# A change to a kernel

A Trainium2 kernel in raw Bass. Each change is traced through the code before it is run; then its result is given, and at the end why.

## The inputs

From the reference program:

~~~python
kernel_name = 'mk_early_fusion_embed_d2_tok_img768_r4_225593'
~~~

The reference program's inputs, by name, type and shape:

~~~text
x: float32 [32, 3, 64, 64]
x_txt: int32 [32, 32]
L0_tok_gamma: float32 [3840]
L0_tok_beta: float32 [3840]
L0_tok_W1: float32 [3840, 384]
L0_tok_b1: float32 [384]
L0_tok_W2: float32 [384, 192]
L0_tok_b2: float32 [192]
L0_txt_basin_coords: float32 [32000, 64]
L0_txt_proj_w: float32 [192, 64]
L0_txt_norm_w: float32 [192]
L0_attn_qkv_w: float32 [576, 192]
L0_attn_qkv_b: float32 [576]
L0_attn_proj_w: float32 [192, 192]
L0_attn_proj_b: float32 [192]
L0_attn_scale: float32 []
L0_attn_riem_scale: float32 []
L0_attn_grass_scale: float32 []
L0_attn_conv_w: float32 [12, 36]
L0_attn_conv_b: float32 [12]
L0_attn_bn_gamma: float32 [12]
L0_attn_bn_beta: float32 [12]
L0_attn_bn_mean: float32 [12]
L0_attn_bn_var: float32 [12]
L0_ffn_f_know: float32 [128, 192, 128]
L0_ffn_r_know: float32 [128, 128, 192]
L0_ffn_W_fk: float32 [192, 64]
L0_ffn_b_fk: float32 [64]
L0_ffn_W_rk: float32 [192, 64]
L0_ffn_b_rk: float32 [64]
L0_ffn_emb_fk: float32 [128, 64]
L0_ffn_emb_rk: float32 [128, 64]
L1_attn_proj_w: float32 [192, 192]
L1_attn_proj_b: float32 [192]
L1_ffn_phi: float32 [192, 64, 1]
L1_ffn_scale: float32 [1]
L1_ffn_w1: float32 [64, 192, 768]
L1_ffn_b1: float32 [64, 768]
L1_ffn_w2: float32 [64, 768, 192]
L1_ffn_b2: float32 [64, 192]
~~~

## The kernel

This version passes the check below. Parts that the changes do not touch are left out, as marked.

~~~python
from contextlib import ExitStack
import numpy as np
import concourse.bass as bass
from concourse import mybir
F32 = mybir.dt.float32
I32 = mybir.dt.int32
U32 = mybir.dt.uint32
ALU = mybir.AluOpType
ACT = mybir.ActivationFunctionType
X = mybir.AxisListType.X
B = 32
SEQ = 48
PATCHES, TEXT = 16, 32
TOK = B * SEQ
D = 192
HALF = 96
PAIR = 2 * SEQ
PAIRS = B // 2
HEADS, HD = 12, 16
# ... lines 20 to 26 left out
VOCAB, BASIN = 32000, 64
RCH = SEQ // 8
NEUR = 128
RANK = 128
TOPK = 4
FT = TOK // 128
SLOT = 32
BLOCKS = 224
EPT = 4
TILES, BPT = 4, 128 // SLOT
GROUPS_OF_SLOTS = BLOCKS // (TILES * BPT)
# ... lines 38 to 40 left out
SLOTS, SHID = 64, 768
HCH = SHID // 128
class Steps:
    def __init__(self, eng, sem, base=0, turn=None, per=0):
        self.eng, self.sem, self.n, self.base, self.turn, self.per = eng, sem, 0, base, turn, per
    def value(self, n):
        return self.base + n if self.turn is None else self.turn * self.per + (self.base + n)
    def then(self, ins):
        self.mark(ins)
        self.eng.wait_ge(self.sem, self.value(self.n))
# ... lines 51 to 53 left out
    def wait(self):
        self.eng.wait_ge(self.sem, self.value(self.n))
def embed(nc, t, h_tok, gathered):
    with ExitStack() as ctx:
        def sb(name, shape, dt=F32):
            return ctx.enter_context(nc.sbuf_tensor(name, shape, dt))
        def pb(name, shape, dt=F32):
            return ctx.enter_context(nc.psum_tensor(name, shape, dt))
        phase = Phase(nc, ctx)
        sem = phase.sem
# ... lines 64 to 80 left out
        ident = sb("ident", [128, 128])
# ... lines 82 to 85 left out
        rows = sb("rows", [128, 8, BASIN])
# ... lines 87 to 97 left out
        PIECES = ((0, 5), (5, 10), (10, 20), (20, 30))
        w1_in = [sem(f"w1_in{i}") for i in range(len(PIECES))]
# ... lines 100 to 117 left out
        def _(sp):
            sp.dma_start(gb[:], t["gb"]).then_inc(gb_in, 16)
            for i, (lo, hi) in enumerate(PIECES):
                sp.dma_start(w1[:, lo:hi], t["W1"][:, lo:hi]).then_inc(w1_in[i], 16)
# ... lines 122 to 138 left out
        def _(pool):
# ... lines 140 to 145 left out
            nc.gpsimd.memset(ident[:], 0.0).then_inc(consts, 1)
# ... lines 147 to 158 left out
        def _(act):
# ... lines 160 to 171 left out
            for n in range(8):
                if n % 4 == 0:
                    act.wait_ge(txT, n // 4 + 1)
                    nc.scalar.activation(rowsT[:, n // 4, :], psS[0][0:BASIN, :], ACT.Copy).then_inc(txT_sb, 1)
# ... lines 176 to 179 left out
                nc.scalar.activation(txt[:, n, :], psS[1 + n % 3][:, 0:D], ACT.Copy).then_inc(tx_free, 1)
# ... lines 181 to 274 left out
        def _(v):
# ... lines 276 to 283 left out
            def by_gamma(g):
                k = PARTS_OF * g
                own = w1g[:, g, 0, :]
# ... lines 287 to 320 left out
            def at(y, x):
# ... lines 322 to 374 left out
    def sem(self, name):
        self.sems.append(self.ctx.enter_context(self.nc.semaphore(name)))
        return self.sems[-1]
# ... lines 378 to 385 left out
def row_statistics(nc, ch, ln_var, ln_std, h, bn, stats, n=1):
    v = nc.vector
    rows = h.shape[1]
# ... lines 389 to 395 left out
    ch.eng.wait_ge(ln_std, n)
# ... lines 397 to 399 left out
        last = nc.vector.tensor_scalar(out[:, r, :], h[:, r, :], stats[:, 0, r:r + 1], by[:, r:r + 1], ALU.subtract, ALU.mult)
    return last
def prepare(nc, t, keep, h_tok, g_dram, m_dram):
    with ExitStack() as ctx:
        def sb(name, shape, dt=F32):
            return ctx.enter_context(nc.sbuf_tensor(name, shape, dt))
        phase = Phase(nc, ctx)
        sem = phase.sem
        h, xT, qkT, ident = keep["h"], keep["xT"], keep["qkT"], keep["ident"]
# ... lines 409 to 411 left out
        MAT = HD * HD
# ... lines 413 to 415 left out
        def after_grams(mats, *shape):
            nonlocal taken
            taken, lo = taken + mats * MAT, taken
# ... lines 419 to 425 left out
        bqk, bg, bpair, own = sb("bqk", [HALF, 4]), sb("bg", [128, HALF]), sb("bpair", [HALF, 2, 4 * HALF]), sb("own2", [HALF, 2])
        stage = sb("stage", [HALF, STEPS, 2, ROWS, B])
        rows = sb("qkrows", [HALF, 2, 2, 4 * HALF])
        lead = sb("lead", [128, NM, HD, HD])
        G, R = (after_grams(NM, NM, HD, HD) for _ in range(2))
# ... lines 431 to 451 left out
        def blocks_out(eng, first, last):
            eng.wait_ge(g_sb, B)
            for n in range(first, last):
# ... lines 455 to 457 left out
                at = slice(HD * head, HD * head + HD)
                eng.dma_start(g_dram[B * g:B * g + B, GH * qk + m].rearrange("b d j -> d b j"),
                              gram[at, :, oh, at]).then_inc(g_out, 16)
# ... lines 461 to 559 left out
        def _(act):
# ... lines 561 to 566 left out
            for g in range(8):
                half, r = g % 2, g // 2
                act.wait_ge(x_ps, g + 1)
                nc.scalar.activation(xT[:, half, 384 * r:384 * r + 384], ps[g % 4][0:HALF, 0:384],
                                     ACT.Copy).then_inc(x_sb, 1)
            for b in range(B):
                act.wait_ge(g_ps, b + 1)
                nc.scalar.activation(gram[:, b].rearrange("p o d -> p (o d)"), ps[GRAM_BANK[b % 4]][0:HALF, 0:4 * HALF],
                                     ACT.Copy).then_inc(g_sb, 1)
# ... lines 576 to 591 left out
            with act.Fori(0, PAIRS // 2) as i:
                for u in range(2):
                    nc.scalar.activation(xst[:, u], xT[:, :, bass.ds((i * 2 + u) * PAIR, PAIR)],
                                         ACT.Copy).then_inc(xst_sb, 1)
                for u in range(2):
                    act.wait_ge(v_ps, i * 2 + (u + 1))
                    nc.scalar.activation(v_all[:, bass.ds(i * 4 + 2 * u, 2), :],
                                         ps[6 + u][0:SEQ, 0:2 * D].rearrange("p (b d) -> p b d", b=2),
                                         ACT.Copy).then_inc(v_sb, 1)
# ... lines 601 to 690 left out
def attend(nc, t, keep, m_dram, *to_clear):
    with ExitStack() as ctx:
        def sb(name, shape, dt=F32):
            return ctx.enter_context(nc.sbuf_tensor(name, shape, dt))
        phase = Phase(nc, ctx)
        sem = phase.sem
        qkT, v_all, kn4, qn4c, Mbd, ident, oT = (keep[n] for n in ("qkT", "v_all", "kn4", "qn4c", "Mbd", "ident", "oT"))
# ... lines 698 to 702 left out
        QX, GX = ([sb(f"{n}{u}", [HALF, 2, PAIR, HEADS_2]) for u in range(2)] for n in ("QX", "GX"))
# ... lines 704 to 710 left out
        psX = ctx.enter_context(nc.psum_tensor("psX", [128, 2, 512], F32))
        W = RCH * SEQ
        Yv, Tv = psY[0:HALF, :, 0:W], psX[0:SEQ, :, 0:W]
        psA = psY[0:HALF, 1, 0:D].rearrange("p (h n) -> p h n", h=2)
        psO = psX[0:HALF, :, W:W + 2 * PAIR].rearrange("p h (b o n) -> p h b o n", b=2, o=2)
# ... lines 716 to 728 left out
        def _(sp):
# ... lines 730 to 733 left out
            for dram in to_clear:
                rows = dram.rearrange("(p r) d -> p (r d)", p=128)
                for n in range(0, rows.shape[1], CLEAR):
                    sp.dma_start(rows[:, n:n + CLEAR], zeros[:]).then_inc(q["cleared"], 16)
            sp.wait_ge(q["cleared"], 16 * sum(dram.shape[0] * dram.shape[1] // (128 * CLEAR) for dram in to_clear))
# ... lines 739 to 750 left out
        def _(pe):
# ... lines 752 to 761 left out
            def scores(p, kind):
# ... lines 763 to 765 left out
                rows = (QX, GX)[kind][p % 2]
# ... lines 767 to 774 left out
            def mixed(p):
# ... lines 776 to 786 left out
                last.then_inc(q["y_ps"], 1)
            def weights_turned(p, bb):
# ... lines 789 to 792 left out
                else:
                    pe.wait_ge(q["t_sb"], 2 * p + 1)
# ... lines 795 to 797 left out
                last.then_inc(q["t_ps"], 1)
            def values(p):
                pe.wait_ge(q["t_sb"], 2 * p + 2)
                for bb in range(2):
                    by_head = pT[:, bb, :].rearrange("p (n o) -> p o n", o=HEADS)
                    for half in range(2):
                        for two in range(HEADS_2 // 2):
                            o, lo = HEADS_2 * half + 2 * two, HALF * half + 2 * HD * two
# ... lines 806 to 833 left out
        def _(act):
            def squared_scores(p):
# ... lines 836 to 838 left out
                nc.scalar.activation(sq[:], psS[:, 0, :, 0:W], ACT.Square, scale=float(np.sqrt(2.0))).then_inc(q["s_sq"], 1)
            def first_scores(p):
                if p:
                    act.wait_ge(q["y_ps"], p)
                nc.scalar.activation(S[0][:], psS[:, 0, :, 0:W], ACT.Copy).then_inc(q["s_k"], 1)
            def grass_scores(p):
                act.wait_ge(q["s_ps"], p + 1)
                if p:
                    act.wait_ge(q["y_ps"], p)
                nc.scalar.activation(S[2][:], psS[:, 1, :, 0:W], ACT.Square).then_inc(q["s_g"], 1)
            def roots(p):
                act.wait_ge(q["w_sb"], p + 1)
                if p:
                    act.wait_ge(q["y_ps"], p)
                nc.scalar.activation(S[1][:], wq[:], ACT.Sqrt).then_inc(q["s_r"], 1)
            def weights_out(p, bb):
                act.wait_ge(q["t_ps"], 2 * p + bb + 1)
                if p:
                    act.wait_ge(q["o_ps"], p)
                nc.scalar.activation(pT[:, bb, :].rearrange("p (a n) -> p a n", a=2), Tv, ACT.Copy).then_inc(q["t_sb"], 1)
# ... lines 859 to 886 left out
        def _(v):
# ... lines 888 to 905 left out
            def less_max(p):
                v.wait_ge(q["y_ps"], p + 1)
                if p >= 2:
                    v.wait_ge(q["t_ps"], 2 * p - 2)
# ... lines 910 to 971 left out
def scatter(nc, rows, pos, i, bank, slots_in, scat):
    for k in range(TOPK):
        nc.gpsimd.indirect_dma_start(slots_in, bass.IndirectOffsetOnAxis(pos[:, 2 * i + bank, k:k + 1], 0),
                                     rows, None).then_inc(scat, 16)
def route(nc, t, keep, xn_dram, h_dram, x_slots, scat, load_first_static):
    with ExitStack() as ctx:
        def sb(name, shape, dt=F32):
            return ctx.enter_context(nc.sbuf_tensor(name, shape, dt))
        h, xT, oT, ident, projT = keep["h"], keep["xT"], keep["oT"], keep["ident"], keep["projT"]
# ... lines 981 to 988 left out
        upper, iota = sb("upper", [128, 128]), sb("iota", [128, NEUR])
# ... lines 990 to 1000 left out
        same = [sb(f"same{f}", [128, FT, TOPK, TOPK]) for f in banks]
        top, sums, norm = ([sb(f"{n}{f}", [128, FT]) for f in banks] for n in ("top", "sums", "norm"))
# ... lines 1003 to 1009 left out
        def sem(n):
            return phase.sem("rt_" + n)
# ... lines 1012 to 1038 left out
        def _(pe):
# ... lines 1040 to 1074 left out
            def counts(u):
# ... lines 1076 to 1085 left out
                nc.tensor.matmul(ps[4][:, 0:NEUR], nbw[u][:], upper[:], start=True, stop=True).then_inc(st_ps[u], 1)
                ranks(f, 2 * half + 1)
                nc.tensor.matmul(ps[5][:, 2:3], upper[:], nbf[u][:], start=True, stop=False)
                nc.tensor.matmul(ps[5][:, 2:3], ident[:], nbf[u][:], start=False, stop=True).then_inc(en_ps[u], 1)
# ... lines 1090 to 1104 left out
            nc.tensor.transpose(ps[7][:, 0:128], emb2[:].rearrange("p f d -> p (f d)"), ident[:]).then_inc(e_ps, 1)
# ... lines 1106 to 1127 left out
        def _(act):
# ... lines 1129 to 1131 left out
            def deviations(part):
                rows = slice(PAIRS // 2 * part, PAIRS // 2 * (part + 1))
                act.wait_ge(ln_var, part + 1)
                nc.scalar.activation(stats[:, 2, rows], stats[:, 1, rows], ACT.Sqrt, bias=eps[0:HALF]).then_inc(ln_std, 1)
            def turned_out(part):
                for g in range(4 * part, 4 * part + 4):
                    half, r = g % 2, g // 2
                    act.wait_ge(x_ps, g + 1)
                    nc.scalar.activation(xT[:, half, CHUNK * r:CHUNK * r + CHUNK], ps[g % 4][0:HALF, 0:CHUNK],
                                         ACT.Copy).then_inc(x_sb, 1)
# ... lines 1142 to 1145 left out
            def scores_out(f, c):
                act.wait_ge(l_ps[f], c + 1)
                nc.scalar.activation(L[f][:, TPC * c:TPC * c + TPC, :].rearrange("p t e -> p (t e)"),
                                     ps[6 + c % 2][:, 0:CHUNK], ACT.Copy).then_inc(l_sb[f], 1)
# ... lines 1150 to 1152 left out
            nc.scalar.activation(embT[:], ps[7][:, 0:128], ACT.Copy).then_inc(e_sb, 1)
# ... lines 1154 to 1184 left out
        def _(v):
# ... lines 1186 to 1200 left out
            def normed(part):
                rows = slice(PAIRS // 2 * part, PAIRS // 2 * (part + 1))
                row_statistics(nc, ch, ln_var, ln_std, h[:, rows, :], bn[:, rows, :], stats[:, :, rows], part + 1)
                scaled_rows(nc, h[:, rows, :], xn[:, rows, :], stats[:, :, rows], stats[:, 3, rows]).then_inc(xn_set, 1)
# ... lines 1205 to 1230 left out
            def placed(u):
                f, half = divmod(u, 2)
                mine = slice(HT * half, HT * half + HT)
                op.memset(junk[:, 0:1], 0.0).then_inc(cums[u], 1)
                wide = first[:].unsqueeze(1).to_broadcast([128, HT, NEUR])
# ... lines 1236 to 1238 left out
                ch.then(op.tensor_scalar(cnt[u][:], ps[5][:, 0:1], float(SLOT - 1), None, ALU.add))
                ch.then(op.tensor_copy(cnti[u][:, 0:1], cnt[u][:]))
                ch.then(op.tensor_scalar(cnti[u][:, 1:2], cnti[u][:, 0:1], SLOT.bit_length() - 1, None, ALU.arith_shift_right))
                ch.then(op.tensor_copy(nbf[u][:], cnti[u][:, 1:2]))
                ch.then(op.tensor_scalar(nbf[u][:], nbf[u][:], -1.0, 0.0, ALU.add, ALU.max))
                op.tensor_copy(nbw[u][:], nbf[u][:].to_broadcast([128, NEUR])).then_inc(nb[u], 1)
                v.wait_ge(st_ps[u], 1)
                ch.then(op.scalar_tensor_tensor(out=start[u][:], in0=ps[4][:, 0:NEUR], scalar=float(SLOT),
                                                in1=beyond[:, 0:NEUR], op0=ALU.mult, op1=ALU.add))
                for n, c in enumerate((2 * half, 2 * half + 1)):
# ... lines 1249 to 1251 left out
                    ch.mark(op.scalar_tensor_tensor(out=ranked[:], in0=rank, scalar=float(SLOT),
                                                    in1=start[u][:].unsqueeze(1).to_broadcast([128, TPC, NEUR]),
# ... lines 1254 to 1261 left out
                at, tile, tile_rows = posf[f][:, mine, :], tile_f[f][:, mine, :], float(128 * GROUPS_OF_SLOTS)
                ch.then(op.tensor_scalar(at, won[f][:, mine, 0:TOPK], -CHOSEN, None, ALU.add))
                ch.then(op.tensor_scalar(tile, at, tile_rows, None, ALU.is_ge))
                for j in range(2, TILES):
                    ch.then(op.scalar_tensor_tensor(out=tile, in0=at, scalar=j * tile_rows, in1=tile,
                                                    op0=ALU.is_ge, op1=ALU.add))
                ch.then(op.tensor_scalar(at, at, float(TILES), None, ALU.mult))
                ch.then(op.scalar_tensor_tensor(out=at, in0=tile, scalar=1.0 - TILES * tile_rows, in1=at,
                                                op0=ALU.mult, op1=ALU.add))
                op.tensor_copy(by_bank(pos, f)[:, mine], at).then_inc(pos_set[u], 1)
# ... lines 1272 to 1275 left out
            def owners_out(u):
                v.wait_ge(b_ps[u], 1)
                ch.then(op.tensor_scalar(ef[u][:], ps[5][0:1, 128:128 + OVERFLOW], float(NEUR - 1), None, ALU.min))
# ... lines 1279 to 1315 left out
            struck(1, 1)
            owners_out(1)
            placed(2)
            owners(2)
            struck(1, 2)
            struck(1, 3)
            numbered(0)
            owners_out(2)
            placed(3)
            owners(3)
            numbered(1)
            owners_out(3)
            weighted(0)
            weighted(1)
        scope.close()
        phase.clear()
def slot_blocks(g):
    chain = [(j, s, GROUPS_OF_SLOTS * BPT * j + BPT * g + s) for j in range(TILES) for s in range(BPT)]
    fixed = [(j, s, c) for j, s, c in chain if c < NEUR]
    return fixed, [(j, s, c - NEUR) for j, s, c in chain if c >= NEUR]
def static_order():
    return [c for g in range(GROUPS_OF_SLOTS) for _, _, c in slot_blocks(g)[0]]
def fixed_columns(g):
    return sum(len(slot_blocks(a)[0]) for a in range(g)) * D
def load_fixed(eng, src, g, dst, loaded):
    eng.dma_start(dst, src[:, fixed_columns(g):fixed_columns(g + 1)]).then_inc(loaded, 16)
FIXED_AHEAD = 10
def routed(nc, t, keep, scat, gath, fixed_in, x_slots, f_slots, g_slots, r_slots, h_in, h_out, xn_out):
    with ExitStack() as ctx:
        def sb(name, shape, dt=F32):
# ... lines 1346 to 1352 stand in the diff
        pos, w4, eid, ident, xr = (keep[n] for n in ("pos", "w4", "eid", "ident", "rows_in"))
        hf = keep["xT_all"][:, 0:FT * RANK].rearrange("p (t r) -> p t r", t=FT)
        h3 = keep["oT_all"][:, 0:FT * D].rearrange("p (t d) -> p t d", t=FT)
        xb = [keep["h_all"][:, TILES * D * u:TILES * D * (u + 1)] for u in range(ROWBUFS)]
# ... lines 1357 to 1363 stand in the diff
        biasr, eps = sb("biasr", [128, D]), sb("eps", [128, 1])
        xnt = yb_all[:, 0:FT * D].rearrange("p (t d) -> p t d", d=D)
        stats, l2, bn = sb("stats", [128, 4, FT]), sb("l2", [128, 3, FT]), sb("bn", [128, FT, 6])
        psT, psO = ([ctx.enter_context(nc.psum_tensor(f"{n}{p}", [128, 512], F32)) for p in range(4)]
                    for n in ("psT", "psO"))
        phase = Phase(nc, ctx)
        def sem(n):
            return phase.sem("rd_" + n)
        h_ld, h_set, dve, ln_sq, ln_std, unit, u_ps, u_sb, rows_out = (sem(n) for n in (
# ... lines 1373 to 1379 stand in the diff
            part, g = divmod(G, NG)
            return part, part // 2, g
        def fixed(g):
            lo, hi = fixed_columns(g), fixed_columns(g + 1)
            if g < FIXED_AHEAD:
                return keep["fixed"][:, lo:hi]
            return rest[:, lo - fixed_columns(FIXED_AHEAD):hi - fixed_columns(FIXED_AHEAD)]
        def chosen_loads(G):
# ... lines 1388 to 1404 stand in the diff
        @block.gpsimd
        def _(pool):
            for i in range(FIRST_TILES, FT):
                scatter(nc, xr[:, i, :], pos, i, 0, x_slots[i // HT], scat[0][i // HT])
            for part in range(PARTS):
                bank, half = divmod(part, 2)
                stored(pool, part)
                for i in range(HT * half, HT * half + HT):
                    if part and i % TPG == 0:
                        read = TPG * TOPK * (2 * part - 1 + i // TPG % 2)
                        if part < 3:
                            pool.wait_ge(acc, read)
                        else:
                            pool.wait_ge(acc3, read - FT * TOPK)
                    for k in range(TOPK):
                        nc.gpsimd.indirect_dma_start(
                            got[bank][:, i - HT * half, k, :], None, SLOTS_OUT[bank][half],
                            bass.IndirectOffsetOnAxis(pos[:, 2 * i + bank, k:k + 1], 0)).then_inc(gath[bank][i // TPG], 16)
                if bank == 0:
                    for i in range(HT * half, HT * half + HT):
                        if i % TPG == 0:
                            pool.wait_ge(acc, TPG * TOPK * (i // TPG + 1))
                        scatter(nc, hf[:, i, :], pos, i, 1, g_slots[half], scat[1][half])
        @block.sync
        def _(sp):
            def load_x(G):
                part, bank, g = where(G)
                if g == 0:
                    sp.wait_ge(scat[bank][part % 2], 16 * HT * TOPK)
                lo = g * TILES * 128
                sp.dma_start(xb[G % ROWBUFS][:, 0:TILES * W_IN[bank]],
                             SLOTS_IN[bank][part % 2][lo:lo + TILES * 128, :].rearrange(
                                 "(p j) d -> p (j d)", j=TILES)).then_inc(x_ld[G % ROWBUFS], 16)
            for u in range(ROWBUFS):
                load_x(u)
            for G in range(RING):
                load_chosen(sp, G, 0)
            for g in range(FIXED_AHEAD, NG):
                load_fixed(sp, FIXED[0], g, fixed(g), fixed_in[g])
            for G in range(ALL):
                part, bank, g = where(G)
                if g + ROWBUFS < NG:
                    sp.wait_ge(t_ps, 2 * G + 2)
                    load_x(G + ROWBUFS)
                sp.wait_ge(y_ps, 2 * G + 2)
                if part == 1:
                    load_fixed(sp, FIXED[1], g, fixed(g), fixed_in[g])
                if G + RING < ALL:
                    load_chosen(sp, G + RING, 0)
                if NG <= g + ROWBUFS and G + ROWBUFS < ALL:
                    load_x(G + ROWBUFS)
                if G == NG:
                    sp.dma_start(biasr[:], t["second_projb"].partition_broadcast(128)).then_inc(h_ld, 16)
                    sp.dma_start(h3, h_in.rearrange("(t p) d -> p t d", p=128)).then_inc(h_ld, 16)
            sp.wait_ge(unit, GATHERS)
            for rows, dst in ((xnt, xn_out), (h3, h_out)):
                sp.dma_start(dst.rearrange("(t p) d -> p t d", p=128), rows).then_inc(rows_out, 16)
# ... lines 1462 to 1479 stand in the diff
                for i, parts in enumerate((((0, 128, 0, 0), (0, 128, 1, 2)), ((64, 128, 1, 1), (0, 64, 0, 1)))):
                    for s in range(BPT):
                        lo, hi, c, piece = parts[s % 2]
                        at = 128 * c + SLOT * s
                        w = RANK * (3 * ((BPT * tile + s) // 2) + piece)
# ... lines 1485 to 1497 stand in the diff
                    pe.wait_ge(wd_ld[G % RING], 16 * chosen_loads(G))
# ... lines 1499 to 1521 stand in the diff
                pe.wait_ge(unit, g + 1)
                for half in range(2):
                    for i in range(TPG):
                        last = nc.tensor.transpose((psT, psO)[half][g][0:HALF, 128 * i:128 * i + 128],
                                                   xnt[:, TPG * g + i, HALF * half:HALF * half + HALF], ident[:])
                last.then_inc(u_ps, 1)
        @block.scalar
        def _(act):
            def turned_out(n):
# ... lines 1531 to 1544 stand in the diff
                act.wait_ge(y_sb, 2 * G + 2)
                lo = g * TILES * 128
                act.dma_start(SLOTS_OUT[bank][part % 2][lo:lo + TILES * 128, :].rearrange("(p j) n -> p (j n)", j=TILES),
                              yb[G % ROWBUFS][:, 0:TILES * W_OUT[bank]]).then_inc(st[G % ROWBUFS], 16)
                if G + RING < ALL:
                    act.wait_ge(y_ps, 2 * G + 2)
                    load_chosen(act, G + RING, 1)
            for G in range(RING):
                load_chosen(act, G, 1)
            for G in range(ALL):
                if G and G % NG == 0:
                    after(G - 1)
                turned_out(2 * G)
                turned_out(2 * G + 1)
                if G % NG:
                    after(G - 1)
            after(ALL - 1)
            def unit_rows_out(g):
                act.wait_ge(u_ps, g + 1)
                for half in range(2):
                    nc.scalar.activation(keep["xT"][:, half, TPG * 128 * g:TPG * 128 * (g + 1)],
                                         (psT, psO)[half][g][0:HALF, 0:TPG * 128], ACT.Copy).then_inc(u_sb, 1)
            act.wait_ge(h_set, 1)
            for g in range(GATHERS):
                tiles = slice(TPG * g, TPG * (g + 1))
                act.wait_ge(ln_sq, g + 1)
                nc.scalar.activation(l2[:, 1, tiles], stats[:, 1, tiles], ACT.Sqrt, scale=float(D))
                nc.scalar.activation(stats[:, 2, tiles], stats[:, 1, tiles], ACT.Sqrt, bias=eps[:]).then_inc(ln_std, 1)
                if g:
                    unit_rows_out(g - 1)
            unit_rows_out(GATHERS - 1)
        @block.vector
        def _(v):
            op = nc.vector
            def out_rows(n):
                G, h = divmod(n, 2)
                bank = where(G)[1]
                cols = 2 * W_OUT[bank]
                v.wait_ge(y_ps, n + 1)
                if h == 0 and G >= ROWBUFS:
                    v.wait_ge(st[G % ROWBUFS], 16 * (G // ROWBUFS))
                op.tensor_copy(yb[G % ROWBUFS][:, cols * h:cols * h + cols], psO[n % 4][:, 0:cols]).then_inc(y_sb, 1)
            def features_joined(g):
                v.wait_ge(gath[0][g], 16 * TPG * TOPK)
                n = TPG * TOPK * g
                for k in range(TOPK):
                    for i in range(TPG * g, TPG * (g + 1)):
                        w, row = w4[:, 2 * i, k:k + 1], got[0][:, i % HT, k, :]
                        if k:
                            v.wait_ge(acc, n - TPG + 1)
                            op.scalar_tensor_tensor(out=hf[:, i, :], in0=row, scalar=w, in1=hf[:, i, :],
                                                    op0=ALU.mult, op1=ALU.add).then_inc(acc, 1)
                        else:
                            op.tensor_scalar(hf[:, i, :], row, w, None, ALU.mult).then_inc(acc, 1)
                        n += 1
            op.memset(eps[:], LN_EPS)
            for part in range(PARTS):
                for n in range(2 * NG):
                    out_rows(2 * NG * part + n)
# ... lines 1604 to 1611 left out
            for g in range(GATHERS):
                tiles = slice(TPG * g, TPG * (g + 1))
                v.wait_ge(gath[1][g], 16 * TPG * TOPK)
                for k in range(TOPK):
                    for i in range(TPG * g, TPG * (g + 1)):
                        if k:
                            v.wait_ge(acc3, n - TPG + 1)
                        op.scalar_tensor_tensor(out=h3[:, i, :], in0=got[1][:, i % HT, k, :], scalar=w4[:, 2 * i + 1, k:k + 1],
                                                in1=h3[:, i, :], op0=ALU.mult, op1=ALU.add).then_inc(acc3, 1)
                        n += 1
                v.wait_ge(acc3, n)
# ... lines 1623 to 1633 left out
def slots(nc, t, keep, h_dram, xn_dram, y_dram, out):
    with ExitStack() as ctx:
        def sb(name, shape, dt=F32):
            return ctx.enter_context(nc.sbuf_tensor(name + "_s", shape, dt))
        h, xT, ident = keep["h"], keep["xT"], keep["ident"]
# ... lines 1639 to 1644 left out
        own = sb("own", [HALF, 2])
# ... lines 1646 to 1656 left out
        names = ("h_in phi_in c_in xn_in set_up dve p_sq p_ps p_std phin lt_ps lt_sb ln_ps "
                 "ln_sb d_sub d_exp c_sub c_exp d_nrm dt_ps d_sb c_nrm ct_ps ct_sb xs_ps xs_sb h_ps h_sb ht_ps h_pre h_act y_ps y_sb "
# ... lines 1659 to 1662 left out
        top, low, all_ = slice(0, 64), slice(64, 128), slice(0, 128)
        XS = ((0, slice(0, 128), all_, 0), (1, slice(128, D), top, 0), (1, slice(0, 64), low, 1), (2, slice(64, D), all_, 1))
# ... lines 1665 to 1667 left out
        def bank(i, rows, cols):
            return ps[i][0:rows, 0:cols]
        @block.sync
        def _(sp):
            sp.dma_start(phi[:], t["phi"]).then_inc(q["phi_in"], 16)
            sp.dma_start(scl[:], t["phi_scale"].partition_broadcast(HALF)).then_inc(q["phi_in"], 16)
            for dst, src in ((own, "own"), (b1, "slot_b1")):
# ... lines 1675 to 1688 left out
            for j in range(TURNS):
# ... lines 1690 to 1692 left out
                sp.wait_ge(q["y_sb"], j + 1)
# ... lines 1694 to 1700 left out
            for part in range(2):
                rows = slice(PAIRS // 2 * part, PAIRS // 2 * (part + 1))
                sp.wait_ge(q["f_sb"], 4 * part + 4)
                sp.dma_start(out.rearrange("(r b) s d -> (b s) r d", b=2)[:, rows], h[:, rows, :]).then_inc(q["stored"], 16)
# ... lines 1705 to 1710 left out
        def _(pe):
# ... lines 1712 to 1752 left out
            def first(j):
                u = j % WBUFS
                pe.wait_ge(w1_ld[u], 16 * (j // WBUFS + 1))
                for c in range(2):
                    cols = slice(SHID // 2 * c, SHID // 2 * (c + 1))
                    for i in range(EPT // 2):
                        x, at = xsT[:, EPT // 2 * j + i], 2 * B * i
# ... lines 1760 to 1762 left out
                    for i in range(EPT // 2):
                        x, at = xsT[:, EPT // 2 * j + i], 2 * B * i
# ... lines 1765 to 1767 left out
            def turned(j):
                pe.wait_ge(q["h_sb"], j + 1)
                for c in range(HCH):
                    last = nc.tensor.transpose(ps[2 + c // 3][:, 128 * (c % 3):128 * (c % 3) + 128],
                                               hrow[:, c // 3, 128 * (c % 3):128 * (c % 3) + 128], ident[:])
                last.then_inc(q["ht_ps"], 1)
            def second(j):
# ... lines 1775 to 1777 left out
                if j:
                    pe.wait_ge(q["y_sb"], j)
# ... lines 1780 to 1783 left out
                last.then_inc(q["y_ps"], 1)
# ... lines 1785 to 1793 left out
            pe.wait_ge(q["y_sb"], TURNS)
# ... lines 1795 to 1811 left out
        def _(act):
# ... lines 1813 to 1816 left out
            for n in range(3):
                act.wait_ge(q["lt_ps"], n + 1)
                nc.scalar.activation(flat[:, 512 * n:512 * n + 512], bank(5 + n, SLOTS, 512), ACT.Copy).then_inc(q["lt_sb"], 1)
            for g in range(2):
                act.wait_ge(q["ln_ps"], g + 1)
                nc.scalar.activation(C[:, 8 * g:8 * g + 8, :], bank(g, HALF, 512).rearrange("p (r n) -> p r n", r=8),
                                     ACT.Copy).then_inc(q["ln_sb"], 1)
# ... lines 1824 to 1827 left out
            for g in range(2):
                for n, (bank_, cols, rows, _) in enumerate(XS):
                    act.wait_ge(q["xs_ps"], 4 * g + n + 1)
                    nc.scalar.activation(xsT[rows, :, n, :].rearrange("p n b -> p b n")[:, 16 * g:16 * g + 16, :],
                                         ps[2 * bank_ + g][rows, :].rearrange("p (b n) -> p b n", b=16),
                                         ACT.Copy).then_inc(q["xs_sb"], 1)
# ... lines 1834 to 1836 left out
            for g in range(4):
                act.wait_ge(q["ct_ps"], g + 1)
                nc.scalar.activation(CT[:, 4 * g:4 * g + 4, :], bank(4 + g, 128, 384).rearrange("p (r m) -> p r m", r=4),
                                     ACT.Copy).then_inc(q["ct_sb"], 1)
        @block.vector
        def _(v):
# ... lines 1843 to 1878 left out
            for bb in range(2):
                last = op.tensor_scalar(Cp[:, :, bb, :], C[:], own[:, bb:bb + 1], None, ALU.mult)
# ... lines 1881 to 1895 left out
            def result(j):
                v.wait_ge(q["y_ps"], j + 1)
                op.tensor_copy(yall[:, j, :], ps[4][:, 0:D]).then_inc(q["y_sb"], 1)
# ... lines 1899 to 1917 left out
def build(nc, t):
# ... lines 1919 to 1922 left out
    x_slots, f_slots, g_slots, r_slots = ([dram(f"{n}_slots{half}", BLOCKS * SLOT, w) for half in range(2)]
                                          for n, w in (("x", D), ("f", RANK), ("g", RANK), ("r", D)))
    h_tok2, h_tok3, unit_dram = (dram(n, TOK, D) for n in ("h_tok2", "h_tok3", "unit_dram"))
    y_dram = dram("y_dram", SLOTS, B, D)
    with ExitStack() as ctx:
# ... lines 1928 to 1932 left out
        def hold(scope, *tensors):
            for name, shape, dt in tensors:
                keep[name] = scope.enter_context(nc.sbuf_tensor("keep_" + name, shape, dt))
        keep = {}
        hold(ctx, ("h_all", [128, PAIRS * D], F32), ("ident", [128, 128], F32), ("xT_all", [128, 2 * TOK], F32))
        keep["h"] = keep["h_all"][0:HALF].rearrange("p (r d) -> p r d", d=D)
        keep["xT"] = keep["xT_all"][0:HALF].rearrange("p (h n) -> p h n", h=2)
        with ExitStack() as outer:
# ... lines 1941 to 1948 left out
            with ExitStack() as scope:
                hold(scope, ("pos", [128, 2 * FT, TOPK], I32), ("w4", [128, 2 * FT, TOPK], F32), ("eid", [1, 4 * OVERFLOW], I32),
                     ("fixed", [128, fixed_columns(FIXED_AHEAD)], F32))
                keep["rows_in"] = keep["oT_all"][:, 0:FT * D].rearrange("p (t d) -> p t d", t=FT)
                def load_first_static(eng):
                    for g in range(FIXED_AHEAD):
                        load_fixed(eng, t["f_static"], g, keep["fixed"][:, fixed_columns(g):fixed_columns(g + 1)], fixed_in[g])
# ... lines 1956 to 1958 left out
def lay_out(a):
    x = a["x"].reshape(B, 3, 8, 8, 4, 2, 8)
    w1 = a["L0_tok_W1"].reshape(5, 3, 2, 8, 2, 8, HID)
    gb = np.stack([a["L0_tok_gamma"], a["L0_tok_beta"]], -1).reshape(5, 3, 2, 8, 2, 8, 2)
    def features(w):
        w = np.concatenate([w[:3], w[3:, :, :, :, ::-1]])
        w = w.transpose(4, 3, 5, 0, 1, 2, 6).reshape(2, 64, 5, 3, 2, -1)
        near, far = np.stack([w[0, :, 3], w[1, :, 4]]), np.stack([w[0, :, 4], w[1, :, 3]])
        own = w[:, :, 0]
        above, below = w[:, :, 1], w[:, :, 2]
        vert_near = np.stack([above[..., 1, :], below[..., 0, :]], -2)
        vert_far = np.stack([above[..., 0, :], below[..., 1, :]], -2)
        return np.stack([own, vert_near, near, vert_far, far], -2).reshape(128, KCH, -1)
    quads = x.transpose(5, 3, 6, 2, 4, 1, 0).reshape(128, 8, 4, 3, B)
    sides = np.zeros_like(quads)
    sides[0:64, :, 0:3], sides[64:128, :, 1:4] = quads[0:64, :, 1:4], quads[64:128, :, 0:3]
    out = {
        "x_quads": quads,
        "x_sides": sides,
        "W1": features(w1),
        "gb": features(gb),
        "gsel": (np.arange(128)[:, None] % 32 == np.arange(2)).astype(np.float32),
        "b1": a["L0_tok_b1"].reshape(3, 128).T,
        "W2": a["L0_tok_W2"].reshape(3, 128, D).transpose(1, 0, 2),
        "b2": a["L0_tok_b2"],
        "text_ids": a["x_txt"].reshape(8, 128).T,
        "basin": a["L0_txt_basin_coords"],
        "txt_projT": a["L0_txt_proj_w"].T,
        "txt_norm": a["L0_txt_norm_w"],
    }
    qk = a["L0_attn_qkv_w"][:2 * D].reshape(2, GROUPS, GH * HD, 2, HALF)
    qkb = a["L0_attn_qkv_b"][:2 * D].reshape(2, GROUPS, GH * HD)
    qk_pair = np.zeros((HALF, 2, 2 * D), np.float32)
    qk_pair[0:SEQ, 0] = a["L0_attn_qkv_b"][:2 * D]
    qk_pair[SEQ:, 1] = a["L0_attn_qkv_b"][:2 * D]
    out |= {
        "bqk_pair": qk_pair,
        "ident": np.eye(128, dtype=np.float32),
        "wqk": a["L0_attn_qkv_w"][:2 * D].T.reshape(2, HALF, 2 * D).transpose(1, 0, 2),
        "bqk": a["L0_attn_qkv_b"][:2 * D].reshape(4, HALF).T,
        "wqk_groups": qk.transpose(4, 3, 1, 0, 2).reshape(HALF, 2, GROUPS, HALF),
        "bqk_groups": np.repeat(qkb.transpose(1, 0, 2).reshape(GROUPS, HALF), B, axis=0),
    }
    d96, d128 = np.arange(HALF), np.arange(128)
    row, head = d128 % 64 // HEADS_2, d128 % 64 % HEADS_2
    used = d128 % 64 < SEQ
    conv = a["L0_attn_conv_w"].reshape(HEADS, 3, 2, HEADS_2)
    mix = np.zeros((128, 3, 8, HEADS), np.float32)
# ... lines 2007 to 2013 stand in the diff
        "rowmask": ((row[:, None] == np.arange(8)) & used[:, None]).astype(np.float32),
        "mask6": (d96[:, None] // HD == np.arange(HEADS_2)).astype(np.float32),
        "wv": a["L0_attn_qkv_w"][2 * D:].T.reshape(2, HALF, D).transpose(1, 0, 2),
        "bv": a["L0_attn_qkv_b"][2 * D:].reshape(2, HALF).T,
        "parity": (d96[:, None] // HD % 2 == np.arange(2)).astype(np.float32),
        "mix": mix.reshape(128, 3, HALF),
        "bncol": np.tile(np.stack(bn, -1), (8, 1)),
        "bnrow": np.tile(np.stack([a["L0_attn_bn_gamma"], a["L0_attn_bn_var"]]), (1, 8)),
        "attn_projT": a["L0_attn_proj_w"].T.reshape(2, HALF, D).transpose(1, 0, 2),
        "attn_projb": a["L0_attn_proj_b"],
        "Wf": np.concatenate([a["L0_ffn_W_fk"], a["L0_ffn_W_rk"]], 1).reshape(2, HALF, 128).transpose(1, 0, 2),
        "bf": np.concatenate([a["L0_ffn_b_fk"], a["L0_ffn_b_rk"]]).reshape(128, 1),
        "emb": np.stack([a["L0_ffn_emb_fk"], a["L0_ffn_emb_rk"]], 1),
        "upper": np.triu(np.ones((128, 128), np.float32), 1),
        "iota": np.tile(np.arange(NEUR, dtype=np.float32), (128, 1)),
        "first": np.tile(np.arange(0, NEUR * SLOT, SLOT, dtype=np.float32), (128, 1)),
        "beyond": np.tile(np.arange((NEUR - 1) * SLOT, -SLOT, -SLOT, dtype=np.float32), (128, 2)),
        "own": (np.arange(HALF)[:, None] // SEQ == np.arange(2)).astype(np.float32),
        "second_projb": a["L1_attn_proj_b"],
        "phi": a["L1_ffn_phi"].reshape(2, HALF, SLOTS).transpose(1, 0, 2),
        "phi_scale": a["L1_ffn_scale"],
        "slot_w1": a["L1_ffn_w1"].reshape(16, 2, 3, 128, SHID).transpose(0, 3, 1, 2, 4).reshape(16, 128, 6 * SHID),
        "slot_w2": a["L1_ffn_w2"].reshape(16, EPT, HCH, 128, D).transpose(0, 3, 1, 2, 4).reshape(16, 128, EPT * HCH * D),
        "slot_b1": a["L1_ffn_b1"].reshape(SLOTS, HCH, 128).transpose(2, 0, 1),
        "slot_b2": a["L1_ffn_b2"],
        "f_know": features_by_expert,
        "r_know": a["L0_ffn_r_know"],
        "f_static": np.stack([pairs[:, 0, 0:128], np.concatenate([pairs[:, 1, 0:64], pairs[:, 0, 128:]], 1), pairs[:, 1, 64:]], 1)
        .transpose(2, 0, 1, 3).reshape(128, NEUR // 2 * 3 * RANK),
        "r_static": a["L0_ffn_r_know"][static_order()].transpose(1, 0, 2).reshape(RANK, NEUR * D),
        "scales": np.stack([a["L0_attn_scale"], a["L0_attn_riem_scale"], a["L0_attn_grass_scale"]]),
    }
    return {n: np.ascontiguousarray(v) for n, v in out.items()}
def kernel(**inputs):
# ... lines 2048 to 2050 left out
    arrays = {"in_" + n: v for n, v in lay_out({n: np.asarray(v) for n, v in inputs.items()}).items()}
# ... lines 2052 to 2057 left out
~~~

## The check

Each version is built for the chip and then run in the instruction-level simulator with its race detector on. The run must end, and the outputs must be finite and agree with the reference within bounds. A version can fail by a data race, a semaphore race, a deadlock, NaN or inf, wrong values, a read of memory that it has not written, or a refusal by the build. The simulator fills memory that was never written with NaN and refuses most reads of bytes that still belong to an earlier tile. The race detector takes semaphore waits and drains, with what follows from them, as order. Queue order serves between TensorE's matmuls and transposes, except in the row-tile case below; on another engine it does not order a compute instruction's write after an earlier compute instruction's read, whatever the distance. It also counts as data races, when nothing orders them, two engines on one PSUM bank and 32-partition quadrant, reads included; two matmuls from different row tiles of one tiling mode into one bank and quadrant; and two Pool instructions in which different Q7 cores both read or both write the same 16 partitions, the cores being counted from each operand's start partition. A wait on an engine's compute instruction covers its earlier compute instructions. Most reads of SBUF or PSUM bytes last written under another tensor's name are refused, padding included.

## Change 1, to the kernel above

~~~diff
--- before.py
+++ after.py
@@ -1346,7 +1346,7 @@
             return ctx.enter_context(nc.sbuf_tensor("rd_" + name, shape, dt))
         NG, RING, ROWBUFS, PARTS = GROUPS_OF_SLOTS, 3, 4, 4
         ALL = PARTS * NG
-        W_IN, W_OUT, HW, PIECES, EACH = (D, RANK), (RANK, D), (HALF, RANK), (2, 1), (2 * RANK, D)
+        W_IN, W_OUT, PIECES = (D, RANK), (RANK, D), (2, 1)
         SLOTS_IN, SLOTS_OUT = (x_slots, g_slots), (f_slots, r_slots)
         FIXED, CHOSEN = (t["f_static"], t["r_static"]), (t["f_know"], t["r_know"])
         GATHERS, TPG, HT = 4, FT // 4, FT // 2
@@ -1357,7 +1357,7 @@
         yb_all = sb("yb", [128, ROWBUFS * TILES * D])
         yb = [yb_all[:, TILES * D * u:TILES * D * (u + 1)] for u in range(ROWBUFS)]
         rest = sb("fixed", [128, fixed_columns(NG) - fixed_columns(FIXED_AHEAD)])
-        wd = [sb(f"wd{u}", [128, 2 * BPT * 2 * RANK]) for u in range(RING)]
+        wd = [sb(f"wd{u}", [128, 2 * BPT * D]) for u in range(RING)]
         xT = [sb(f"xT{p}", [128, 2 * 2 * 128]) for p in range(4)]
         got_all = sb("got", [128, HT * TOPK * D])
         got = [got_all[:, 0:HT * TOPK * w].rearrange("p (t k d) -> p t k d", t=HT, k=TOPK) for w in W_OUT]
@@ -1373,7 +1373,8 @@
             "h_ld", "h_set", "dve", "ln_sq", "ln_std", "unit", "u_ps", "u_sb", "rows_out"))
         x_ld, st = ([sem(f"{n}{u}") for u in range(ROWBUFS)] for n in ("x_ld", "st"))
         wd_ld = [sem(f"wd_ld{u}") for u in range(RING)]
-        t_ps, t_sb, y_ps, y_sb, acc, acc3 = (sem(n) for n in ("t_ps", "t_sb", "y_ps", "y_sb", "acc", "acc3"))
+        t_ps, t_sb, y_ps, y_sb, rows_half, acc, acc3 = (sem(n) for n in (
+            "t_ps", "t_sb", "y_ps", "y_sb", "rows_half", "acc", "acc3"))
         scope = ctx.enter_context(ExitStack())
         block = scope.enter_context(nc.Block())
         def where(G):
@@ -1388,17 +1389,16 @@
             return sum(len(slot_blocks(H % NG)[1]) for H in range(G % RING, G + 1, RING))
         def load_chosen(eng, G, share):
             part, bank, g = where(G)
-            each = EACH[bank]
             for i, (_, _, place) in enumerate(slot_blocks(g)[1]):
                 if (i % 8 in (1, 4, 6)) == share:
                     at = part * OVERFLOW + place
                     e = eng.value_load(eid[0:1, at:at + 1])
-                    eng.dma_start(wd[G % RING][0:HW[bank], each * i:each * i + each],
+                    eng.dma_start(wd[G % RING][:, D * i:D * i + D],
                                   CHOSEN[bank][bass.ds(e, 1)].rearrange("e p n -> p (e n)")).then_inc(wd_ld[G % RING], 16)
         def columns(bank, g, j):
             if bank:
-                return ((0, RANK),)
-            return ((0, 128), (64, 128)) if BPT * j < len(slot_blocks(g)[0]) else ((0, HALF), (HALF, HALF))
+                return ((0, RANK, 1),)
+            return ((0, 128, 1), (64, 128, 1)) if BPT * j < len(slot_blocks(g)[0]) else ((0, 128, 1), (128, 64, 2))
         def stored(eng, part):
             for u in range(ROWBUFS):
                 eng.wait_ge(st[u], 16 * len(range(u, NG * (part + 1), ROWBUFS)))
@@ -1462,18 +1462,24 @@
             sp.wait_ge(rows_out, 2 * 16)
         @block.tensor
         def _(pe):
-            def turned(n):
+            def turned_tile(n, j):
                 G, h = divmod(n, 2)
                 part, bank, g = where(G)
-                if h == 0:
+                if h == 0 and j == 0:
                     pe.wait_ge(x_ld[G % ROWBUFS], 16 * (G // ROWBUFS + 1))
-                for j in range(2):
-                    for c in range(PIECES[bank]):
-                        lo, rows = columns(bank, g, 2 * h + j)[c]
-                        lo += W_IN[bank] * (2 * h + j)
-                        at = 128 * (PIECES[bank] * j + c)
-                        last = nc.tensor.transpose(psT[n % 4][0:rows, at:at + 128], xb[G % ROWBUFS][:, lo:lo + rows], ident[:])
-                last.then_inc(t_ps, 1)
+                for c in range(PIECES[bank]):
+                    lo, width, times = columns(bank, g, 2 * h + j)[c]
+                    lo += W_IN[bank] * (2 * h + j)
+                    at = 128 * (PIECES[bank] * j + c)
+                    last = nc.tensor.transpose(psT[n % 4][0:width, at:at + 128], xb[G % ROWBUFS][:, lo:lo + width], ident[:])
+                    if times == 2:
+                        last = nc.tensor.matmul(psT[n % 4][width:2 * width, at:at + 128], xb[G % ROWBUFS][:, lo:lo + width],
+                                                ident[:], start=True, stop=True)
+                if j:
+                    last.then_inc(t_ps, 1)
+            def turned(n):
+                turned_tile(n, 0)
+                turned_tile(n, 1)
             def fixed_feature(n, j, tile):
                 buf = fixed(n // 2 % NG)
                 out, x = psO[n % 4][:, RANK * j:RANK * j + RANK], xT[n % 4][:, 2 * 128 * j:2 * 128 * (j + 1)]
@@ -1485,13 +1491,28 @@
                         last = nc.tensor.matmul(out[SLOT * s:SLOT * s + SLOT], x[lo:hi, at:at + SLOT], buf[lo:hi, w:w + RANK],
                                                 start=(i == 0), stop=(i == 1))
                 return last
+            def chosen_feature(n, j, tile, step, last_step=False):
+                G = n // 2
+                own, chosen = slot_blocks(G % NG)
+                out, x = psO[n % 4][:, RANK * j:RANK * j + RANK], xT[n % 4][:, 2 * 128 * j:2 * 128 * (j + 1)]
+                for i, (jj, s, _) in enumerate(chosen):
+                    if jj != tile:
+                        continue
+                    if step == 0:
+                        nc.tensor.matmul(out[SLOT * s:SLOT * s + SLOT], x[:, SLOT * s:SLOT * s + SLOT],
+                                         wd[G % RING][:, D * i:D * i + RANK], start=True, stop=False)
+                        continue
+                    upper = (s + step) % 2
+                    lo, at = 64 * upper, 128 + SLOT * s
+                    last = nc.tensor.matmul(out[SLOT * s:SLOT * s + SLOT, lo:lo + 64], x[lo:lo + 64, at:at + SLOT],
+                                            wd[G % RING][lo:lo + 64, D * i + RANK:D * i + D], start=False, stop=last_step)
+                return None if step == 0 else last
+            def halves_until(n):
+                return sum(TILES - len(slot_blocks(G % NG)[0]) // BPT for G in range(n // 2 + 1))
             def product(n):
                 G, h = divmod(n, 2)
                 part, bank, g = where(G)
-                hw, pieces, out = HW[bank], PIECES[bank], W_OUT[bank]
                 own, chosen = slot_blocks(g)
-                weights = {(j, s): (fixed(g), i) for i, (j, s, _) in enumerate(own)}
-                weights |= {(j, s): (wd[G % RING], i) for i, (j, s, _) in enumerate(chosen)}
                 if h == 0:
                     pe.wait_ge(fixed_in[g], 16 * (bank + 1))
                 else:
@@ -1499,23 +1520,39 @@
                 if n >= 4:
                     pe.wait_ge(y_sb, n - 3)
                 pe.wait_ge(t_sb, n + 1)
-                for j in range(2):
-                    if bank == 0 and BPT * (2 * h + j) < len(own):
-                        last = fixed_feature(n, j, 2 * h + j)
-                        continue
-                    for c in range(pieces):
+                if bank:
+                    weights = {(j, s): (fixed(g), i) for i, (j, s, _) in enumerate(own)}
+                    weights |= {(j, s): (wd[G % RING], i) for i, (j, s, _) in enumerate(chosen)}
+                    for j in range(2):
                         for s in range(BPT):
                             ring, i = weights[2 * h + j, s]
-                            lo = (pieces * i + c) * out
-                            at = 128 * (pieces * j + c) + SLOT * s
-                            last = nc.tensor.matmul(psO[n % 4][SLOT * s:SLOT * s + SLOT, out * j:out * j + out],
-                                                    xT[n % 4][0:hw, at:at + SLOT], ring[0:hw, lo:lo + out],
-                                                    start=(c == 0), stop=(c == pieces - 1))
+                            at = 128 * j + SLOT * s
+                            last = nc.tensor.matmul(psO[n % 4][SLOT * s:SLOT * s + SLOT, D * j:D * j + D],
+                                                    xT[n % 4][:, at:at + SLOT], ring[:, D * i:D * i + D], start=True, stop=True)
+                    if n + 2 < 2 * ALL:
+                        turned(n + 2)
+                elif h == 0:
+                    for j in range(2):
+                        last = fixed_feature(n, j, j)
+                    turned(n + 2)
+                elif BPT * 2 < len(own):
+                    last = fixed_feature(n, 0, 2)
+                    chosen_feature(n, 1, 3, 0)
+                    chosen_feature(n, 1, 3, 1).then_inc(rows_half, 1)
+                    turned(n + 2)
+                    pe.wait_ge(rows_half, halves_until(n))
+                    last = chosen_feature(n, 1, 3, 2, True)
+                else:
+                    for j in range(2):
+                        chosen_feature(n, j, 2 + j, 0)
+                        chosen_feature(n, j, 2 + j, 1 + j).then_inc(rows_half, 1)
+                        turned_tile(n + 2, j)
+                        pe.wait_ge(rows_half, halves_until(n) - 1 + j)
+                        last = chosen_feature(n, j, 2 + j, 2 - j, True)
                 last.then_inc(y_ps, 1)
             turned(0)
+            turned(1)
             for n in range(2 * ALL):
-                if n + 1 < 2 * ALL:
-                    turned(n + 1)
                 product(n)
             pe.wait_ge(y_sb, 2 * ALL)
             for g in range(GATHERS):
@@ -1531,14 +1568,8 @@
                 G, h = divmod(n, 2)
                 part, bank, g = where(G)
                 each = PIECES[bank] * 128
-                rows = [columns(bank, g, 2 * h + j)[0][1] for j in range(2)]
                 act.wait_ge(t_ps, n + 1)
-                if rows[0] == rows[1]:
-                    last = nc.scalar.activation(xT[n % 4][0:rows[0], 0:2 * each], psT[n % 4][0:rows[0], 0:2 * each], ACT.Copy)
-                else:
-                    for j in range(2):
-                        cols = slice(each * j, each * j + each)
-                        last = nc.scalar.activation(xT[n % 4][0:rows[j], cols], psT[n % 4][0:rows[j], cols], ACT.Copy)
+                last = nc.scalar.activation(xT[n % 4][:, 0:2 * each], psT[n % 4][:, 0:2 * each], ACT.Copy)
                 last.then_inc(t_sb, 1)
             def after(G):
                 part, bank, g = where(G)
@@ -2007,7 +2038,8 @@
     for p in d128[used]:
         mix[p, :, row[p], :] = conv[:, :, p // 64, head[p]].T
     pairs = a["L0_ffn_f_know"][static_order()].reshape(NEUR // 2, 2, D, RANK)
-    features_by_expert = a["L0_ffn_f_know"].reshape(NEUR, 2, HALF, RANK).transpose(0, 2, 1, 3).reshape(NEUR, HALF, 2 * RANK)
+    last64 = a["L0_ffn_f_know"][:, 128:].reshape(NEUR, 64, 2, 64).transpose(0, 2, 1, 3).reshape(NEUR, 128, 64)
+    features_by_expert = np.concatenate([a["L0_ffn_f_know"][:, 0:128], last64], 2)
     bn = [a["L0_attn_" + n] for n in ("conv_b", "bn_mean", "bn_gamma", "bn_beta", "bn_var")]
     out |= {
         "headsum": ((d96[:, None] // HD == np.arange(64) % HEADS_2) & (np.arange(64) < SEQ)).astype(np.float32),
~~~

### Trace

1. Hunks in order.
   - `HW` and `EACH` are deleted.
   - `wd` shrinks from 2·4·2·128 = 2048 to 2·4·192 = 1536 columns.
   - Semaphore `rows_half` is added.
   - `load_chosen` writes 128 partitions by `D` columns, and `columns` returns triples with a repeat count.
   - `turned` is split into `turned_tile`, with an extra matmul into `psT[64:128]`.
   - `chosen_feature` and `halves_until` are new, and `product` is rewritten to call `turned(n + 2)`.
   - The prologue is `turned(0)`, `turned(1)`.
   - `turned_out` copies all 128 partitions of `psT` to `xT`.
   - `features_by_expert` gets a new layout.

2. Geometry. `slot_blocks` gives c = 56j + 4g + s, and c < 128 is fixed. For g = 0..3, tiles 0, 1 and 2 are fixed (12 blocks) and tile 3 is chosen (4). For g = 4..13, tiles 0 and 1 are fixed (8) and tiles 2 and 3 are chosen (8). The highest `wd` column is 192·7 + 192 = 1536, the exact size.

3. Layout of chosen weights. `[:, 0:128]` fills columns 0..127. `last64` has shape (128, 64, 2, 64), transposed to (128, 2, 64, 64) and then reshaped to 128 × 64. Partitions 0..63 hold rows 128..191 for outputs 0..63; partitions 64..127 hold the same rows for outputs 64..127. The concatenation is [128, 128, 192], so `"e p n -> p (e n)"` gives [128, 192], equal to the destination. `r_know` is [128, 128, 192] too. Every byte of `wd` that is used is loaded under its own name.

4. Transposed input. For a chosen tile the pieces are `(0, 128, 1), (128, 64, 2)`. The second transposes features 128..191 to `psT[0:64]`. The matmul then writes `psT[64:128]` with lhsT `xb[:, lo:lo+64]` (K = 128, M = 64) and rhs `ident`, giving x transposed again. The output starts at partition 64, a legal column tile, and all of these use the full row height, so no row tile differs. For bank 0, j = 0,1 and c = 0,1 cover columns 0..511 on all 128 partitions; for bank 1, columns 0..255. Does the wide activation read unwritten PSUM? No: those writes cover it. An unwritten padding row of `xb` would poison the identity product, but such a row would come from slot memory that the check already refuses to read unwritten; the clears of `to_clear` exist for that, and their argument list is left out.

5. Arithmetic of `chosen_feature`. Step 0 multiplies features 0..127 into all 128 outputs with `start=True`. Steps 1 and 2 use `upper = (s + step) % 2`. For s = 0, step 1 takes partitions 64..127 into outputs 64..127 and step 2 takes 0..63 into outputs 0..63. For s = 1 the two are swapped. Each output half gets features 128..191 exactly once. `x[.., 128 + SLOT*s]` is piece 1, since `at = 128*(2j + 1)` equals 256j + 128. Both operands start at partition `lo`.

6. Accumulation bits. By the Trainium skill's PSUM page, a first matmul clears bits over the whole bank in its quadrants. Can the j = 1 start disturb an open j = 0 group? In both h = 1 branches tile j = 0 is finished before the step 0 of j = 1. Step 0 sets the bits of 128 columns, so both half-width adds accumulate. The last flag is set on a matmul that writes only one half of the columns; the same page says this flag has no observable effect on hardware.

7. Row tiles in one bank and quadrant. `fixed_feature` ends with rows 64..127 for even s and 0..63 for odd s.
   - g < 4: step 1 uses the same assignment, so it does not clash. Step 2 is opposite and follows `pe.wait_ge(rows_half, halves_until(n))`.
   - g ≥ 4: j = 0 runs 0, 1, wait, 2. Then j = 1 runs 0, 2, wait, 1. The j = 1 step 2 repeats the row tile just used, and the last step 1 is behind the second wait.
   
   The increment sits on the s = 3 matmul of the first half step, and a wait on it covers the earlier matmuls. K = 128 matmuls belong to another tiling mode.

8. Counts of `rows_half`. G = 0: one increment, wait 1. G = 3: wait 4. G = 4: increments to 5 and 6, waits 6−1+0 = 5 and 6. G = 13: 4 + 20 = 24, waits 23 and 24. G = 27: 48, waits 47 and 48. Each wait equals the increments issued just before it, so none can be met early or hang.

9. The next user of `psO[n%4]` is n + 4, after `y_sb >= n + 1`, which follows `y_ps` of n. The `y_ps` increment is on the last matmul in every branch: for chosen tiles the final half step, for the others the matmul preceding `turned(n + 2)`. Row-tile changes between users are thus ordered, and so are VectorE reads.

10. Reuse of `psT`. `turned(n + 2)` overwrites the bank that activation n − 2 read, needing `t_sb >= n - 1`; `product(n)` has already waited for n + 1. With n = 2, `turned(4)` writes bank 0 after t_sb ≥ 3. ScalarE may be reading bank 3 then, a different bank. The prologue uses banks 0 and 1 only.

11. Reuse of `xT`. Activation m overwrites what `product(m − 4)` read. It waits `t_ps >= m + 1`, signalled by a transpose or its duplicate matmul inside `product(m − 2)`, later in TensorE order than `product(m − 4)`; that page of the skill says matmuls finish in program order. `xb` is reloaded after `t_ps >= 2G + 2`, signalled by the last instruction of `turned_tile(.., 1)`, the duplicate matmul included.

12. Deadlock. The only outside wait in `turned` is `x_ld`, for h = 0. For even n it falls after `product(n)`'s matmuls and before `product(n + 1)`, exactly where the old loop had it. At n = 54, `turned(56)` still stands between products 54 and 55. For odd n, `turned(n + 2)` has h = 1 and no load wait, so delaying `y_ps` behind it cannot close a cycle. Bank 0 stops at n = 55, so `turned(57)` is in range; bank 1 has `n + 2 < 2 * ALL`, 112. `t_ps` still receives one increment per n.

13. `wd` overwrite. `load_chosen` for G + 3 follows `y_ps >= 2G + 2` on both queues, which now stands on the last half step of `product(2G + 1)`. Loads per group stay one DMA per block, so `chosen_loads` holds, and the wait stands in the h = 1 path before any chosen read.

14. Leftovers. No printed line still uses `HW`, `EACH` or `hw`. One semaphore is added through `sem`, so the phase owns its clearing; the clear lines are left out.

15. Weighing. The riskiest new access is the second half step into a bank and quadrant just written from the other row tile; `pe.wait_ge(rows_half, ...)` with matching counts closes it. Data layout, coverage of PSUM and the earlier transposes all check out, leaving only unseen builder limits. The forecast is that the version passes.

Verdict before the run: it passes the check (chance of passing: 88 in 100).

### Result

The version passed the check. It also gave the right result on a Trainium2 chip.

## Why change 1 passed

A near version failed with a data race:

~~~text
PsumBankConflict: PSUM bank conflict (core 0): PE WRITE(psO1) and the earlier PE WRITE(psO1) both use PSUM bank 5, partitions 0-31, and nothing orders them: the earlier instruction is PE instruction #2022 and engine PE is only synchronized with PE instructions through #1997. PSUM collision: two Tensor Engine matmuls from different row tiles (stationary operands at SBUF partitions 64 and 0, tiling mode 64x32) write the same PSUM bank quadrant (partitions 0-31 and 0-31) without ordering. The PE array runs different row tiles of one tiling mode concurrently; on trn2 this is NRT error 1004 (PSUM_COLLISION) at 4 or more fp32 columns per matmul and silently wrong sums at 1-2 columns.
[cut]
~~~

From that version to this one:

~~~diff
--- before.py
+++ after.py
@@ -1374,5 +1374,6 @@
         x_ld, st = ([sem(f"{n}{u}") for u in range(ROWBUFS)] for n in ("x_ld", "st"))
         wd_ld = [sem(f"wd_ld{u}") for u in range(RING)]
-        t_ps, t_sb, y_ps, y_sb, acc, acc3 = (sem(n) for n in ("t_ps", "t_sb", "y_ps", "y_sb", "acc", "acc3"))
+        t_ps, t_sb, y_ps, y_sb, rows_half, acc, acc3 = (sem(n) for n in (
+            "t_ps", "t_sb", "y_ps", "y_sb", "rows_half", "acc", "acc3"))
         scope = ctx.enter_context(ExitStack())
         block = scope.enter_context(nc.Block())
@@ -1502,9 +1503,11 @@
                                          wd[G % RING][:, D * i:D * i + RANK], start=True, stop=False)
                         continue
-                    upper = (s + step + 1) % 2
+                    upper = (s + step) % 2
                     lo, at = 64 * upper, 128 + SLOT * s
                     last = nc.tensor.matmul(out[SLOT * s:SLOT * s + SLOT, lo:lo + 64], x[lo:lo + 64, at:at + SLOT],
                                             wd[G % RING][lo:lo + 64, D * i + RANK:D * i + D], start=False, stop=last_step)
                 return None if step == 0 else last
+            def halves_until(n):
+                return sum(TILES - len(slot_blocks(G % NG)[0]) // BPT for G in range(n // 2 + 1))
             def product(n):
                 G, h = divmod(n, 2)
@@ -1536,13 +1539,15 @@
                     last = fixed_feature(n, 0, 2)
                     chosen_feature(n, 1, 3, 0)
-                    chosen_feature(n, 1, 3, 1)
+                    chosen_feature(n, 1, 3, 1).then_inc(rows_half, 1)
                     turned(n + 2)
+                    pe.wait_ge(rows_half, halves_until(n))
                     last = chosen_feature(n, 1, 3, 2, True)
                 else:
                     for j in range(2):
                         chosen_feature(n, j, 2 + j, 0)
-                        chosen_feature(n, j, 2 + j, 1)
+                        chosen_feature(n, j, 2 + j, 1 + j).then_inc(rows_half, 1)
                         turned_tile(n + 2, j)
-                        last = chosen_feature(n, j, 2 + j, 2, True)
+                        pe.wait_ge(rows_half, halves_until(n) - 1 + j)
+                        last = chosen_feature(n, j, 2 + j, 2 - j, True)
                 last.then_inc(y_ps, 1)
             turned(0)
~~~

The place most likely to break is `psO[n % 4]`. There, 64-row matmuls from SBUF partitions 0 and 64 write one bank and one 32-partition quadrant. The rule comes from the message and from the PSUM skill page: different row tiles of one tiling mode need a synchronised order there, and TensorE issue order does not give it.

Two things keep the rule. Parity makes neighbouring uses match. For s = 0, `fixed_feature` ends on rows 64 to 127, and `upper = (s + step) % 2` puts step 1 there too. For g of 4 or more, the second tile's half steps start with step 2, on the row tile on which the first tile ended. Each remaining switch stands behind `pe.wait_ge(rows_half, ...)`, whose value equals the increments issued so far: 1 at n = 1, then 5 and 6 at G = 4. The wait on `y_sb` orders the next user of the bank.

The near version had `(s + step + 1) % 2` and no `rows_half`. The message names psO1, partitions 0-31, and row tiles at 64 and 0. The pair is the end of `fixed_feature` against step 1; step 1 against step 2 comes after it. The new parity removes the first switch, and the semaphore orders the second. The instruction-level simulator and a chip run both passed.

The trace in hindsight. The forecast was right. Step 7 decided it, with the counts of step 8: 1, 4, 5 and 6, 23 and 24, 47 and 48, all of which recount correctly.

Step 13 is false where it places the `y_ps` increment "on the last half step of `product(2G+1)`" for every G. That holds for bank 0 only; in bank 1 it sits on the s = 3 full 128-row matmul of j = 1. Step 9 has the same slip in "for chosen tiles the final half step". The reload order holds in both banks.

Step 4 rested on left-out clear arguments for unwritten padding rows, and step 14 on left-out semaphore clears. The clean run settles both for this check.

To carry over. When a 128-row contraction is split into 64-row matmuls on one PSUM bank and quadrant, list the stationary start partition of each successive 64-row write, previous tile included, and require a wait or an explicit drain at every change between row tiles of one tiling mode.
